# A change to a kernel

A Trainium2 kernel in Tile for eight cores. Each change is traced through the code before it is run; then its result is given, and at the end why.

## The reference

~~~python
import numpy as np
import jax
import jax.numpy as jnp
def _softmax(x, axis=-1):
    return jax.nn.softmax(x, axis=axis)
def _gelu(x):
    return jax.nn.gelu(x, approximate=True)
def _silu(x):
    return jax.nn.silu(x)
def _sigmoid(x):
    return jax.nn.sigmoid(x)
def _layernorm(x, axis=-1, eps=1e-5):
    m = jnp.mean(x, axis=axis, keepdims=True)
    v = jnp.var(x, axis=axis, keepdims=True)
    return (x - m) / jnp.sqrt(v + eps)
def _scatter_add(tgt, idx, src, axis=0):
    return tgt.at[idx].add(src)
def _segment_sum(src, seg, n):
    return jax.ops.segment_sum(src, seg, n)
kernel_name = 'mk_adj_resnorm_d2_adj_512_af1137'
def setup_float32(seed: int = 0):
    np.random.seed(seed)
    _w = jnp.asarray
    def _rec_inputs():
        import jax
        import jax.numpy as jnp
        _gk = jax.random.key(0)
        x = -0.0005207 + 1.001 * jax.random.normal(jax.random.fold_in(_gk, 1), (128, 128, 512), jnp.float32)
        _a = jax.random.bernoulli(jax.random.fold_in(_gk, 2), 0.0625, (128, 128, 128))
        _a = jnp.logical_or(_a, jnp.swapaxes(_a, -1, -2))
        _a = jnp.logical_or(_a, jnp.eye(128, dtype=bool))
        _af = _a.astype(jnp.float32)
        adj = _af
        return x, adj
    x, adj = _rec_inputs()
    def _L0_gnn_setup():
        import jax, jax.numpy as jnp
        import numpy as np
        N = 4096
        F_IN = 512
        UNITS = 64
        HEADS = 8
        NEG_BIG = -10000000000.0
        key = jax.random.key(0)
        ks = jax.random.split(key, 7)
        X = jax.random.normal(ks[0], (1, N, F_IN), dtype=jnp.float32)
        A = (jax.random.uniform(ks[1], (1, N, N)) < 0.008).astype(jnp.float32)
        A = jnp.maximum(A, jnp.eye(N, dtype=jnp.float32)[None])
        glorot = lambda k, shp: jax.random.uniform(k, shp, jnp.float32, -1.0, 1.0) * jnp.sqrt(6.0 / (shp[-2] + shp[-1]))
        W = glorot(ks[2], (HEADS, F_IN, UNITS))
        b = jnp.zeros((HEADS, UNITS), dtype=jnp.float32)
        a_self = glorot(ks[3], (HEADS, UNITS, 1))[..., 0]
        a_neigh = glorot(ks[4], (HEADS, UNITS, 1))[..., 0]
        return {'X': X, 'A': A, 'W': W, 'b': b, 'a_self': a_self, 'a_neigh': a_neigh}
    _L0_gnn_all = _L0_gnn_setup()
    _L0_gnn_in = {k: v for k, v in _L0_gnn_all.items() if k in ('W', 'b', 'a_self', 'a_neigh', )}
    del _L0_gnn_all
    def _L1_gnn_setup():
        import jax, jax.numpy as jnp
        import numpy as np
        EPS_LN = 1e-05
        def hypergraph_conv(x, adj, W, b):
            N, C, _ = adj.shape
            H = (adj != 0).astype(x.dtype)
            w = adj.reshape(N, -1)[:, :C]
            xw = jnp.einsum('ncd,hd->nch', x, W)
            Dn = jnp.einsum('nce,ne->nc', H, w)
            Dn = jnp.where(Dn > 0, 1.0 / Dn, 0.0)
            Be = H.sum(axis=1)
            Be = jnp.where(Be > 0, 1.0 / Be, 0.0)
            m = Be[:, :, None] * jnp.einsum('nce,nch->neh', H, xw)
            out = Dn[:, :, None] * jnp.einsum('nce,neh->nch', H, m)
            return out + b
        def layer_norm(x, g, b):
            mu = jnp.mean(x, axis=-1, keepdims=True)
            var = jnp.var(x, axis=-1, keepdims=True)
            return (x - mu) * jax.lax.rsqrt(var + EPS_LN) * g + b
        key = jax.random.key(0)
        ks = jax.random.split(key, 4)
        N, C, Din, Dh, Dout = (16, 1024, 512, 1024, 512)
        x = jax.random.normal(ks[0], (N, C, Din), dtype=jnp.float32)
        adj = jax.random.uniform(ks[1], (N, C, C), dtype=jnp.float32, minval=0.1, maxval=1.0)
        W1 = jax.random.normal(ks[2], (Dh, Din), dtype=jnp.float32) * (1.0 / np.sqrt(Din))
        b1 = jnp.zeros((Dh,), dtype=jnp.float32)
        gamma = jnp.ones((Dh,), dtype=jnp.float32)
        beta = jnp.zeros((Dh,), dtype=jnp.float32)
        W2 = jax.random.normal(ks[3], (Dout, Dh), dtype=jnp.float32) * (1.0 / np.sqrt(Dh))
        b2 = jnp.zeros((Dout,), dtype=jnp.float32)
        return {'x': x, 'adj': adj, 'W1': W1, 'b1': b1, 'gamma': gamma, 'beta': beta, 'W2': W2, 'b2': b2}
    _L1_gnn_all = _L1_gnn_setup()
    _L1_gnn_in = {k: v for k, v in _L1_gnn_all.items() if k in ('W1', 'b1', 'gamma', 'beta', 'W2', 'b2', )}
    del _L1_gnn_all
    return {
        "x": x,
        "adj": adj,
        "L0_gnn_W": _L0_gnn_in["W"],
        "L0_gnn_b": _L0_gnn_in["b"],
        "L0_gnn_a_self": _L0_gnn_in["a_self"],
        "L0_gnn_a_neigh": _L0_gnn_in["a_neigh"],
        "L1_gnn_W1": _L1_gnn_in["W1"],
        "L1_gnn_b1": _L1_gnn_in["b1"],
        "L1_gnn_gamma": _L1_gnn_in["gamma"],
        "L1_gnn_beta": _L1_gnn_in["beta"],
        "L1_gnn_W2": _L1_gnn_in["W2"],
        "L1_gnn_b2": _L1_gnn_in["b2"],
    }
def reference_float32(x, adj, L0_gnn_W, L0_gnn_b, L0_gnn_a_self, L0_gnn_a_neigh, L1_gnn_W1, L1_gnn_b1, L1_gnn_gamma, L1_gnn_beta, L1_gnn_W2, L1_gnn_b2):
    import jax
    import jax.numpy as jnp
    def _L0_gnn_ref(X, A, W, b, a_self, a_neigh):
        import jax, jax.numpy as jnp
        import numpy as np
        N = 4096
        F_IN = 512
        UNITS = 64
        HEADS = 8
        NEG_BIG = -10000000000.0
        feats = jnp.einsum('bnf,hfu->bhnu', X, W)
        e_self = jnp.einsum('bhnu,hu->bhn', feats, a_self)
        e_neigh = jnp.einsum('bhnu,hu->bhn', feats, a_neigh)
        dense = e_self[..., :, None] + e_neigh[..., None, :]
        dense = jax.nn.leaky_relu(dense, negative_slope=0.2)
        dense = dense + NEG_BIG * (1.0 - A[:, None, :, :])
        att = jax.nn.softmax(dense, axis=-1)
        out = jnp.einsum('bhij,bhju->bhiu', att, feats) + b[None, :, None, :]
        out = out.transpose(0, 2, 1, 3).reshape(X.shape[0], X.shape[1], HEADS * UNITS)
        return jax.nn.relu(out)
    def _L1_gnn_ref(x, adj, W1, b1, gamma, beta, W2, b2):
        import jax, jax.numpy as jnp
        import numpy as np
        EPS_LN = 1e-05
        def hypergraph_conv(x, adj, W, b):
            N, C, _ = adj.shape
            H = (adj != 0).astype(x.dtype)
            w = adj.reshape(N, -1)[:, :C]
            xw = jnp.einsum('ncd,hd->nch', x, W)
            Dn = jnp.einsum('nce,ne->nc', H, w)
            Dn = jnp.where(Dn > 0, 1.0 / Dn, 0.0)
            Be = H.sum(axis=1)
            Be = jnp.where(Be > 0, 1.0 / Be, 0.0)
            m = Be[:, :, None] * jnp.einsum('nce,nch->neh', H, xw)
            out = Dn[:, :, None] * jnp.einsum('nce,neh->nch', H, m)
            return out + b
        def layer_norm(x, g, b):
            mu = jnp.mean(x, axis=-1, keepdims=True)
            var = jnp.var(x, axis=-1, keepdims=True)
            return (x - mu) * jax.lax.rsqrt(var + EPS_LN) * g + b
        h = jax.nn.relu(hypergraph_conv(x, adj, W1, b1))
        h = layer_norm(h, gamma, beta)
        y = hypergraph_conv(h, adj, W2, b2)
        return y + x
    x = _layernorm(x + _L0_gnn_ref(x, adj, L0_gnn_W, L0_gnn_b, L0_gnn_a_self, L0_gnn_a_neigh), axis=-1)
    x = _layernorm(x + _L1_gnn_ref(x, adj, L1_gnn_W1, L1_gnn_b1, L1_gnn_gamma, L1_gnn_beta, L1_gnn_W2, L1_gnn_b2), axis=-1)
    return x
def setup_inputs():
    return {k: jnp.asarray(v).astype(jnp.bfloat16) for k, v in setup_float32(0).items()}
def reference(**inputs):
    out = reference_float32(**{k: v.astype(jnp.float32) for k, v in inputs.items()})
    return jax.tree.map(lambda v: v.astype(jnp.bfloat16), out)
~~~

## The kernel

This version passes the check below.

~~~python
from concourse import mybir
import concourse.bass as bass
from concourse.libnrt import PhysicalAddress, get_dma_mask_from_physical, logical_to_physical_core_id
BF = mybir.dt.bfloat16
F32 = mybir.dt.float32
A = mybir.AluOpType
ACT = mybir.ActivationFunctionType
ET = mybir.EngineType
NB = 16
G = 2
NG = NB // G
SAFE = 50.0
RG = [list(range(8))]
def input_shard_spec():
    ax = ("core_a", "core_b", "hbm")
    return {"x": (ax, None, None), "adj": (ax, None, None)}
def kernel(tc, ins, outs):
    nc = tc.nc
    x, adj = ins["x"], ins["adj"]
    W, b0 = ins["L0_gnn_W"], ins["L0_gnn_b"]
    a_s, a_n = ins["L0_gnn_a_self"], ins["L0_gnn_a_neigh"]
    W1, b1 = ins["L1_gnn_W1"], ins["L1_gnn_b1"]
    gam, bet = ins["L1_gnn_gamma"], ins["L1_gnn_beta"]
    W2, b2 = ins["L1_gnn_W2"], ins["L1_gnn_b2"]
    out = outs[0]
    V, S, P_, T, SP = nc.vector, nc.scalar, nc.gpsimd, nc.tensor, nc.sync
    def bc(ap, shape):
        return ap.to_broadcast(shape)
    with (
        tc.tile_pool(name="const", bufs=1) as cp,
        tc.tile_pool(name="work", bufs=2) as wp,
        tc.tile_pool(name="ppz", bufs=2, space=bass.MemoryType.PSUM) as ppz,
        tc.tile_pool(name="pmm", bufs=2, space=bass.MemoryType.PSUM) as pmm,
        tc.tile_pool(name="slow", bufs=1) as sp,
        tc.tile_pool(name="pacc", bufs=1, space=bass.MemoryType.PSUM) as pacc,
        tc.tile_pool(name="php", bufs=2, space=bass.MemoryType.PSUM) as php,
        tc.tile_pool(name="dram", bufs=1, space=bass.MemoryType.DRAM) as dp,
    ):
        every = {ET.PE, ET.SP, ET.DVE, ET.Activation, ET.Pool}
        order = tc.manual_schedule(engines=every)
        order.__enter__()
        wz = cp.tile([128, 256], BF, name="wz")
        def keep_warm(n):
            pt = pacc.tile([128, 2, 512], F32, name="acc")
            for _ in range(n):
                T.matmul(pt[:, 0, 0:256], lhsT=wz[:, 0:128], rhs=wz[:], start=True, stop=True)
        ident = cp.tile([128, 128], BF, name="ident")
        identf = cp.tile([128, 128], F32, name="identf")
        V.memset(identf[:], 0.0)
        V.memset(wz[:], 0.5)
        keep_warm(9)
        P_.affine_select(out=identf[:], in_=identf[:], compare_op=A.not_equal, fill=1.0, base=0,
                         pattern=[[-1, 128]], channel_multiplier=1)
        V.tensor_copy(out=ident[:], in_=identf[:])
        ones1 = cp.tile([128, 1], BF, name="ones1")
        V.memset(ones1[:], 1.0)
        epsc = cp.tile([128, 1], F32, name="epsc")
        V.memset(epsc[:], 1e-5)
        mhalf = cp.tile([128, 1], F32, name="mhalf")
        V.memset(mhalf[:], -0.5)
        warm = cp.tile([128, 1], F32, name="warm")
        S.activation(out=warm[:], in_=epsc[:], func=ACT.Exp)
        Ab = cp.tile([128, 8, 2, 2], BF, name="Ab")
        V.memset(Ab[:], 0.0)
        w1 = cp.tile([128, NB, 2], BF, name="w1")
        V.memset(w1[:], 1.0)
        hTs = []
        for i in range(2):
            h_ = cp.tile([128, 8, G, 130], BF, name=f"hT{i}")
            V.memset(h_[:, :, :, 128:130], 1.0)
            hTs.append(h_)
        xs = [cp.tile([128, G, 512], BF, name=f"x{g}") for g in range(NG)]
        Wsb = cp.tile([128, 8, 4, 64], BF, name="Wsb")
        W1n = cp.tile([128, 8, 512], BF, name="W1n")
        W2n = cp.tile([128, 4, 1024], BF, name="W2n")
        b0B = cp.tile([128, 512], BF, name="b0B")
        b2B = cp.tile([128, 512], BF, name="b2B")
        An = cp.tile([128, NB, 128], BF, name="An")
        avec = cp.tile([16, 2, 64], BF, name="avec")
        cvec = cp.tile([24, 128], BF, name="cvec")
        wrow = cp.tile([NB, 128], BF, name="wrow")
        xv = x.rearrange("(g n) c d -> g c n d", n=G)
        adv = adj.rearrange("n c e -> c n e")
        W1v = W1.rearrange("(a p) d -> p a d", p=128)
        SP.dma_start(xs[0][:], xv[0])
        SP.dma_start(avec[0:8, :, :], bc(a_s[:, :].unsqueeze(1), [8, 2, 64]))
        SP.dma_start(avec[8:16, :, :], bc(a_n[:, :].unsqueeze(1), [8, 2, 64]))
        P_.dma_start(wrow[:], adj[:, 0, :])
        P_.dma_start(cvec[0:8, :], b1.rearrange("(k p) -> k p", p=128))
        P_.dma_start(cvec[8:16, :], gam.rearrange("(k p) -> k p", p=128))
        P_.dma_start(cvec[16:24, :], bet.rearrange("(k p) -> k p", p=128))
        SP.dma_start(Wsb[:].rearrange("p h k u -> p h (k u)"), W.rearrange("h (p k) u -> p h (k u)", k=4))
        SP.dma_start(An[:, 0:4, :], adv[:, 0:4, :])
        SP.dma_start(b0B[:], b0.rearrange("h u -> (h u)").partition_broadcast(128))
        SP.dma_start(xs[1][:], xv[1])
        SP.dma_start(W1n[:, 0:4, :], W1v[:, 0:4, :])
        SP.dma_start(W1n[:, 4:8, :], W1v[:, 4:8, :])
        SP.dma_start(xs[2][:], xv[2])
        SP.dma_start(xs[3][:], xv[3])
        SP.dma_start(W2n[:], W2.rearrange("(a p) h -> p a h", p=128))
        SP.dma_start(xs[4][:], xv[4])
        gsc = cp.tile([128, 8, 2], BF, name="gsc")
        rows = cp.tile([2, 512], BF, name="rows")
        sel = cp.tile([2, 2, 128], BF, name="sel")
        V.tensor_copy(out=sel[:], in_=bc(ident[0:2, 0:2].unsqueeze(2), [2, 2, 128]))
        xTs = [cp.tile([128, 4, G, 128], BF, name=f"xT{g}") for g in range(NG)]
        def xpose(g, act=False):
            for n in range(G):
                pt = ppz.tile([128, 4, 128], BF, name="pz") if n else pmm.tile([128, 4, 128], BF, name="mm")
                xk = xs[g][:, n, :].rearrange("p (f k) -> p k f", k=4)
                for k in range(4):
                    T.transpose(pt[:, k, :], xk[:, k, :], ident[:])
                if n == 0 or act:
                    S.copy(out=xTs[g][:, :, n, :], in_=pt[:])
                else:
                    V.tensor_copy(out=xTs[g][:, :, n, :], in_=pt[:])
        Wa = cp.tile([128, 4, 16], BF, name="Wa")
        WT = cp.tile([128, 4, 4, 128], BF, name="WT")
        ccol = cp.tile([128, 24], F32, name="ccol")
        def wa_part():
            pa_ = php.tile([128, 16], BF, name="hp")
            T.transpose(pa_[:], avec[:].rearrange("p a u -> p (a u)"), ident[0:16, 0:16])
            for k2 in range(2):
                rows = slice(64 * k2, 64 * k2 + 64)
                V.tensor_copy(out=Ab[rows, :, k2, :], in_=pa_[rows, :].rearrange("p (t h) -> p h t", t=2))
            for c in range(4):
                pt = ppz.tile([128, 4, 128], BF, name="pz") if c > 1 else pmm.tile([128, 4, 128], BF, name="mm")
                for m in range(4):
                    h, kp = 2 * c + m // 2, m % 2
                    T.transpose(pt[:, m, :], Wsb[:, h, 2 * kp:2 * kp + 2, :].rearrange("p k u -> p (k u)"), ident[:])
                if c % 2:
                    S.copy(out=WT[:, c], in_=pt[:])
                else:
                    V.tensor_copy(out=WT[:, c], in_=pt[:])
        def wa_sum():
            pw = php.tile([128, 8, 2, 4], F32, name="hp")
            for h in range(8):
                for kp in range(2):
                    T.matmul(pw[:, h, kp, :], lhsT=WT[:, h // 2, 2 * (h % 2) + kp, :],
                             rhs=Ab[:, h].rearrange("p k t -> p (k t)"), start=True, stop=True)
            for t in range(2):
                V.tensor_copy(out=Wa[:, :, 8 * t:8 * t + 8],
                              in_=pw[:].rearrange("p h kp (k t) -> p (kp k) h t", t=2)[:, :, :, t])
        sc = cp.tile([128, NB, 16], F32, name="sc")
        E8 = cp.tile([128, NB, 8, 2], BF, name="E8")
        E2 = cp.tile([128, NB, 8], BF, name="E2")
        Fb = [cp.tile([128, 4, 8, 128], BF, name=f"F{q}") for q in range(4)]
        def scores(b0_, nb):
            ps = php.tile([128, nb, 16], F32, name="hp")
            for j in range(nb):
                g, n = (b0_ + j) // G, (b0_ + j) % G
                for k in range(4):
                    T.matmul(ps[:, j, :], lhsT=xTs[g][:, k, n, :], rhs=Wa[:, k, :], start=k == 0, stop=k == 3)
            scs = cp.tile([128, nb, 8], F32, name=f"scs{b0_}")
            V.tensor_copy(out=scs[:], in_=ps[:, :, 0:8])
            V.tensor_copy(out=sc[:, b0_:b0_ + nb, :], in_=ps[:])
            return scs
        def factors(b0_, nb, scs):
            ns = slice(b0_, b0_ + nb)
            pst = php.tile([8 * nb, 128], F32, name="hp")
            T.transpose(pst[:], scs[:].rearrange("p a b -> p (a b)"), identf[:])
            Fr = cp.tile([8 * nb, 128], BF, name=f"Fr{b0_}")
            S.activation(out=Fr[:], in_=pst[:], func=ACT.Exp, scale=-0.8)
            S.activation(out=E8[:, ns], in_=bc(sc[:, ns, 8:16].unsqueeze(3), [128, nb, 8, 2]), func=ACT.Exp, scale=0.8)
            S.activation(out=E2[:, ns, :], in_=sc[:, ns, 8:16], func=ACT.Exp, scale=0.2)
            return Fr
        fds = {}
        def rows_out(b0_, nb, Fr):
            fds[b0_] = fd = dp.tile([8 * nb, 128], BF, name=f"fd{b0_}")
            SP.dma_start(fd[:], Fr[:])
        def rows_in(b0_, nb):
            fd = fds[b0_]
            for a in range(0, nb, 2):
                j = (b0_ + a) % 4
                SP.dma_start(Fb[(b0_ + a) // 4][:, j:j + 2].rearrange("p a h i -> p (a h i)"),
                             fd[8 * a:8 * a + 16, :].rearrange("a i -> (a i)").partition_broadcast(128))
        def rows_dma(b0_, nb, Fr):
            rows_out(b0_, nb, Fr)
            rows_in(b0_, nb)
        def rows_pe(b0_, Fr):
            for a in range(2):
                for hh in range(2):
                    pf = ppz.tile([128, 4, 128], F32, name="pz") if a else pmm.tile([128, 4, 128], F32, name="mm")
                    for m in range(4):
                        r = 8 * a + 4 * hh + m
                        T.matmul(pf[:, m, :], lhsT=bc(ident[0:16, r:r + 1], [16, 128]), rhs=Fr[:], start=True, stop=True)
                    (S.copy if hh else V.tensor_copy)(out=Fb[b0_ // 4][:, (b0_ + a) % 4, 4 * hh:4 * hh + 4, :], in_=pf[:])
        def flag_a(b0_, nb):
            mx = cp.tile([128, 1], F32, name=f"mx{b0_}")
            V.tensor_reduce(out=mx[:], in_=sc[:, b0_:b0_ + nb, :], axis=mybir.AxisListType.XY, op=A.max,
                            apply_absolute_value=True)
            return mx
        def flag_b(b0_, mx):
            pm = php.tile([1, 128], F32, name="hp")
            T.transpose(pm[:], mx[:], identf[:])
            mr = cp.tile([1, 1], F32, name=f"mr{b0_}")
            V.tensor_reduce(out=mr[:], in_=pm[:], axis=mybir.AxisListType.X, op=A.max)
            fl = cp.tile([1, 1], mybir.dt.int32, name=f"fl{b0_}")
            V.tensor_scalar(out=fl[:], in0=mr[:], scalar1=SAFE, scalar2=None, op0=A.is_le)
            return fl
        H = cp.tile([128, NB, 128], BF, name="H")
        HT = cp.tile([128, NB, 128], BF, name="HT")
        GT = cp.tile([128, NB, 128], BF, name="GT")
        Be = cp.tile([128, NB], F32, name="Be")
        G1 = cp.tile([128, NB], F32, name="G1")
        def guarded_recip(dst, src):
            msk = wp.tile([128, 4, 2], F32, name="msk")
            V.tensor_scalar(out=msk[:], in0=src, scalar1=0.0, scalar2=None, op0=A.is_gt)
            V.tensor_scalar(out=dst, in0=src, scalar1=1e-30, scalar2=None, op0=A.max)
            V.reciprocal(out=dst, in_=dst)
            V.tensor_tensor(out=dst, in0=dst, in1=msk[:], op=A.mult)
        def edge_w():
            pc = php.tile([128, NB], BF, name="hp")
            T.transpose(pc[:], wrow[:], ident[0:NB, 0:NB])
            V.tensor_copy(out=w1[:, :, 0], in_=pc[:])
        def small_cols():
            pc = php.tile([128, 24], BF, name="hp")
            T.transpose(pc[:], cvec[:], ident[0:24, 0:24])
            V.tensor_copy(out=ccol[:], in_=pc[:])
            V.tensor_scalar(out=gsc[:, :, 0], in0=ccol[:, 16:24], scalar1=0.5, scalar2=None, op0=A.mult)
            V.tensor_scalar(out=gsc[:, :, 1], in0=ccol[:, 8:16], scalar1=-1.0 / 1024, scalar2=None, op0=A.mult)
        def adj_h(q):
            ns = slice(4 * q, 4 * q + 4)
            V.tensor_scalar(out=H[:, ns, :], in0=An[:, ns, :], scalar1=0.0, scalar2=None, op0=A.not_equal)
        def adj_ht(q):
            ns = slice(4 * q, 4 * q + 4)
            p1 = pmm.tile([128, 4, 128], F32, name="mm")
            for j in range(4):
                T.matmul(p1[:, j, :], lhsT=H[:, 4 * q + j, :], rhs=ident[:], start=True, stop=True)
            S.copy(out=HT[:, ns, :], in_=p1[:])
        dgs, Us = {}, {}
        def adj_deg(q):
            ns = slice(4 * q, 4 * q + 4)
            pd = php.tile([128, 4, 4], F32, name="hp")
            for j in range(4):
                T.matmul(pd[:, j, 2:3], lhsT=H[:, 4 * q + j, :], rhs=ones1[:], start=True, stop=True)
                T.matmul(pd[:, j, 0:2], lhsT=HT[:, 4 * q + j, :], rhs=w1[:, 4 * q + j, :], start=True, stop=True)
            dd = wp.tile([128, 4, 2], F32, name="dd")
            guarded_recip(dd[:], pd[:, :, 0:3:2])
            V.tensor_copy(out=Be[:, ns], in_=dd[:, :, 1])
            V.tensor_tensor(out=G1[:, ns], in0=dd[:, :, 0], in1=pd[:, :, 1], op=A.mult)
            dg = wp.tile([128, 4, 128], BF, name="dg", bufs=2)
            for j in range(4):
                V.tensor_scalar(out=dg[:, j, :], in0=ident[:], scalar1=dd[:, j, 0:1], scalar2=None, op0=A.mult)
            dgs[q] = dg
        def adj_u_pe(q):
            dg = dgs.pop(q)
            Us[q] = p2 = ppz.tile([128, 4, 128], F32, name="pz")
            for j in range(4):
                T.matmul(p2[:, j, :], lhsT=H[:, 4 * q + j, :], rhs=dg[:, j, :], start=True, stop=True)
        def adj_u_out(q):
            ns = slice(4 * q, 4 * q + 4)
            p2 = Us.pop(q)
            U = wp.tile([128, 4, 128], BF, name="U", bufs=2)
            V.tensor_tensor(out=U[:], in0=p2[:], in1=bc(Be[:, ns].unsqueeze(2), [128, 4, 128]), op=A.mult)
            Us[q] = U
        def adj_u(q):
            adj_u_pe(q)
            adj_u_out(q)
        def adj_g(q):
            ns = slice(4 * q, 4 * q + 4)
            U = Us.pop(q)
            p3 = ppz.tile([128, 4, 128], F32, name="pz")
            for j in range(4):
                T.matmul(p3[:, j, :], lhsT=HT[:, 4 * q + j, :], rhs=U[:, j, :], start=True, stop=True)
            S.copy(out=GT[:, ns, :], in_=p3[:])
        W1T = cp.tile([128, 4, 1024], BF, name="W1T")
        W2T = cp.tile([128, 8, 512], BF, name="W2T")
        vB = cp.tile([128, 2, 512], BF, name="vB")
        def w1_t(hb):
            pt = php.tile([128, 4, 128], BF, name="hp") if hb % 2 else ppz.tile([128, 4, 128], BF, name="pz")
            for k in range(4):
                T.transpose(pt[:, k, :], W1n[:, hb, k * 128:(k + 1) * 128], ident[:])
            S.copy(out=W1T[:, :, hb * 128:(hb + 1) * 128], in_=pt[:])
        def w2_t(hb):
            pt = php.tile([128, 4, 128], BF, name="hp") if hb % 2 else ppz.tile([128, 4, 128], BF, name="pz")
            for o4 in range(4):
                T.transpose(pt[:, o4, :], W2n[:, o4, hb * 128:(hb + 1) * 128], ident[:])
            V.tensor_copy(out=W2T[:, hb, :], in_=pt[:].rearrange("p a b -> p (a b)"))
        def w1s(*hbs):
            for hb in hbs:
                w1_t(hb)
        def w2s(*hbs):
            for hb in hbs:
                w2_t(hb)
        def w2_rows():
            pr = php.tile([2, 512], F32, name="hp")
            for hb in range(8):
                T.matmul(pr[:], lhsT=gsc[:, hb, :], rhs=W2T[:, hb, :], start=hb == 0, stop=hb == 7)
            S.copy(out=rows[:], in_=pr[:])
        def w2_spread(t):
            pv = php.tile([128, 512], F32, name="hp")
            T.matmul(pv[:], lhsT=sel[:, t, :], rhs=rows[:], start=True, stop=True)
            S.copy(out=vB[:, t, :], in_=pv[:])
        def w2_scale():
            for hb in range(8):
                V.tensor_scalar(out=W2T[:, hb, :], in0=W2T[:, hb, :], scalar1=ccol[:, 8 + hb:9 + hb], scalar2=None, op0=A.mult)
        def w2_centre(e, *hbs):
            for hb in hbs:
                e.tensor_tensor(out=W2T[:, hb, :], in0=W2T[:, hb, :], in1=vB[:, 1, :], op=A.add)
        sT = dp.tile([NB, 16, 128], F32, name="sT")
        mT = dp.tile([NB, 8, 128], F32, name="mT")
        def guard(fl, b0_, nb, last):
            rv = nc.values_load(fl[0:1, 0:1], engines=[ET.DVE, ET.Activation, ET.SP], min_val=0, max_val=1)
            with tc.If(rv < 1):
                for b in range(b0_, b0_ + nb):
                    SP.dma_start(sT[b].rearrange("k j -> j k"), sc[:, b, :])
                    nBt = sp.tile([128, 8, 128], F32, name="sl0")
                    SP.dma_start(nBt[:].rearrange("p h j -> p (h j)"),
                                 sT[b, 8:16].rearrange("h j -> (h j)").partition_broadcast(128))
                    big = sp.tile([128, 128], F32, name="big")
                    V.tensor_scalar(out=big[:], in0=An[:, b, :], scalar1=0.0, scalar2=-1e30, op0=A.is_equal, op1=A.mult)
                    V.tensor_tensor(out=nBt[:], in0=nBt[:], in1=bc(big[:].unsqueeze(1), [128, 8, 128]), op=A.add)
                    m8 = sp.tile([128, 8], F32, name="m8")
                    V.tensor_reduce(out=m8[:], in_=nBt[:], axis=mybir.AxisListType.X, op=A.max)
                    V.tensor_tensor(out=m8[:], in0=m8[:], in1=sc[:, b, 0:8], op=A.add)
                    V.scalar_tensor_tensor(out=m8[:], in0=m8[:], scalar=0.2, in1=m8[:], op0=A.mult, op1=A.max)
                    SP.dma_start(mT[b].rearrange("h i -> i h"), m8[:])
                    sB = sp.tile([128, 8, 128], F32, name="sl0")
                    SP.dma_start(sB[:].rearrange("p h i -> p (h i)"),
                                 sT[b, 0:8].rearrange("h i -> (h i)").partition_broadcast(128))
                    mB = sp.tile([128, 8, 128], F32, name="sl1")
                    SP.dma_start(mB[:].rearrange("p h i -> p (h i)"), mT[b].rearrange("h i -> (h i)").partition_broadcast(128))
                    V.tensor_tensor(out=sB[:], in0=sB[:], in1=bc(sc[:, b, 8:16].unsqueeze(2), [128, 8, 128]), op=A.add)
                    V.scalar_tensor_tensor(out=sB[:], in0=sB[:], scalar=0.2, in1=sB[:], op0=A.mult, op1=A.max)
                    V.tensor_tensor(out=sB[:], in0=sB[:], in1=mB[:], op=A.subtract)
                    V.tensor_scalar(out=sB[:], in0=sB[:], scalar1=0.0, scalar2=None, op0=A.min)
                    S.activation(out=Fb[b // 4][:, b % 4], in_=sB[:], func=ACT.Exp)
                V.memset(E8[:, b0_:b0_ + nb], 0.0)
                V.memset(E2[:, b0_:b0_ + nb], 1.0)
                if last:
                    S.activation(out=warm[:], in_=epsc[:], func=ACT.Sqrt)
        late = {"exp": True}
        stages = [dp.tile([8, 128 * 512], BF, name=f"stage{b}") for b in range(NB)]
        D = {}
        def tl(key, b, shape, dt=BF, bufs=2):
            D[key, b] = wp.tile(shape, dt, name=key, bufs=bufs)
            return D[key, b]
        def feats(b):
            g, n = b // G, b % G
            D["pf", b] = pf = pmm.tile([128, 512], F32, name="mm")
            for k in range(4):
                T.matmul(pf[:], lhsT=xTs[g][:, k, n, :], rhs=Wsb[:, :, k, :], start=k == 0, stop=k == 3)
            fr = tl("fr", b, [128, 8, 64])
            S.copy(out=fr[:], in_=pf[:].rearrange("p (h u) -> p h u", u=64))
        def bias(b):
            fb = tl("fb", b, [128, 512])
            P_.tensor_tensor(out=fb[:], in0=D["fr", b][:].rearrange("p h u -> p (h u)"), in1=b0B[:], op=A.add)
        def fe(b):
            if ("fb", b) not in D:
                bias(b)
            fb = D["fb", b]
            fe = tl("fe", b, [128, 8, 66], bufs=3)
            P_.tensor_copy(out=fe[:, :, 64], in_=E2[:, b, :])
            P_.tensor_tensor(out=fe[:, :, 0:64], in0=fb[:].rearrange("p (h u) -> p h u", u=64),
                             in1=bc(E2[:, b, :].unsqueeze(2), [128, 8, 64]), op=A.mult)
        def probs(b):
            Pm = tl("Pm", b, [128, 8, 128])
            V.tensor_tensor(out=Pm[:].rearrange("p h (i t) -> p h i t", t=2),
                            in0=Fb[b // 4][:, b % 4].rearrange("p h (i t) -> p h i t", t=2),
                            in1=bc(E8[:, b].unsqueeze(2), [128, 8, 64, 2]), op=A.max)
        def mask_probs(b):
            Pm = D["Pm", b]
            Pq = tl("Pq", b, [128, 8, 128])
            V.tensor_tensor(out=Pq[:], in0=Pm[:], in1=bc(HT[:, b, :].unsqueeze(1), [128, 8, 128]), op=A.mult)
        def attend(b):
            fe, Pq = D["fe", b], D["Pq", b]
            D["acc", b] = acc = pacc.tile([128, 2, 512], F32, name="acc")
            for h in range(8):
                T.matmul(acc[:, h // 4, (h % 4) * 65:(h % 4) * 65 + 65], lhsT=Pq[:, h, :], rhs=fe[:, h, 0:65], start=True, stop=True)
        def stats(key, b, z):
            V.bn_stats(out=tl(key + "s", b, [128, 6], F32)[:], in_=z)
        def aggr(key, b):
            V.bn_aggr(out=tl(key + "m", b, [128, 2], F32)[:], in_=D[key + "s", b][:])
        def root(key, b, var):
            r = tl(key + "r", b, [128, 1], F32)
            if late.get("exp"):
                late["pool", key, b] = True
                P_.tensor_scalar(out=r[:], in0=var, scalar1=1e-5, scalar2=None, op0=A.add)
                P_.tensor_tensor(out=r[:], in0=r[:], in1=mhalf[:], op=A.pow)
            else:
                S.activation(out=r[:], in_=var, func=ACT.Sqrt, bias=epsc[:])
        def rstd(key, b):
            r = D[key + "r", b]
            if ("pool", key, b) in late:
                return r[:]
            V.reciprocal(out=r[:], in_=r[:])
            return r[:]
        def acc_out(b):
            rl = tl("rl", b, [128, 2, 256])
            S.activation(out=rl[:].rearrange("p a (h u) -> p a h u", u=64),
                         in_=D["acc", b][:, :, 0:260].rearrange("p a (h u) -> p a h u", u=65)[:, :, :, 0:64], func=ACT.Relu)
        def ln1_r(b):
            r = tl("r", b, [128, 2, 4, 2])
            with nc.allow_low_precision(reason="one rounding of the softmax scale, as fine as the bf16 rows it scales"):
                V.reciprocal(out=r[:], in_=bc(D["acc", b][:, :, 64:260:65].unsqueeze(3), [128, 2, 4, 2]))
        def ln1_t(b):
            V.tensor_tensor(out=tl("t", b, [128, 512])[:].rearrange("p (h i t) -> p h i t", h=8, t=2),
                            in0=D["rl", b][:].rearrange("p a (h i t) -> p (a h) i t", h=4, t=2),
                            in1=bc(D["r", b][:].rearrange("p a h t -> p (a h) t").unsqueeze(2), [128, 8, 32, 2]), op=A.mult)
        def ln1_z(b):
            V.tensor_tensor(out=tl("z1", b, [128, 512])[:], in0=D["t", b][:], in1=xs[b // G][:, b % G, :], op=A.add)
        def ln1_s(b):
            stats("a", b, D["z1", b][:])
        def ln1_g(b):
            aggr("a", b)
        def ln1_b(b):
            root("a", b, D["am", b][:, 1:2])
        def ln1_c(b):
            V.tensor_scalar(out=tl("y", b, [128, 512], bufs=5)[:], in0=D["z1", b][:], scalar1=D["am", b][:, 0:1],
                            scalar2=rstd("a", b), op0=A.subtract, op1=A.mult)
        def resid_a(b):
            S.activation(out=tl("rn", b, [128, 512])[:], in_=vB[:, 0, :], func=ACT.Identity, scale=G1[:, b:b + 1])
        def resid_p(b):
            rn2 = tl("rn2", b, [128, 512])
            P_.tensor_tensor(out=rn2[:], in0=D["rn", b][:], in1=b2B[:], op=A.add)
            P_.tensor_tensor(out=tl("yb", b, [128, 512], bufs=3)[:], in0=D["y", b][:], in1=rn2[:], op=A.add)
        def resid(b):
            resid_a(b)
            resid_p(b)
        def spread(b):
            g, n = b // G, b % G
            if n == 0:
                tl("GyT", g, [128, 4, G, 128])
            D["pg", b] = pg = php.tile([128, 4, 128], F32, name="hp")
            for k in range(4):
                T.matmul(pg[:, k, :], lhsT=D["y", b][:, k * 128:(k + 1) * 128], rhs=GT[:, b, :], start=True, stop=True)
        def spread_out(b):
            S.copy(out=D["GyT", b // G][:, :, b % G, :], in_=D["pg", b][:])
        def hidden(g, *hbs):
            hT, gy = hTs[g % 2], D["GyT", g]
            for hb in hbs:
                ph = php.tile([128, G * 128], F32, name="hp")
                for k in range(4):
                    T.matmul(ph[:], lhsT=W1T[:, k, hb * 128:(hb + 1) * 128], rhs=gy[:, k].rearrange("p n c -> p (n c)"),
                             start=k == 0, stop=k == 3)
                S.activation(out=hT[:, hb, :, 0:128], in_=ph[:].rearrange("p (n c) -> p n c", c=128), func=ACT.Relu,
                             bias=ccol[:, hb:hb + 1])
        def second_a(b):
            hT, n = hTs[b // G % 2], b % G
            D["pz", b] = pz = ppz.tile([128, 512], F32, name="pz")
            D["gr", b] = gr = php.tile([128, 129], F32, name="hp")
            for hb in range(4):
                T.matmul(pz[:], lhsT=hT[:, hb, n, 0:128], rhs=W2T[:, hb, :], start=hb == 0, stop=False)
            for hb in range(8):
                T.matmul(gr[:], lhsT=hT[:, hb, n, 0:128], rhs=hT[:, hb, n, 0:129], start=hb == 0, stop=hb == 7)
        def second_b(b):
            hT, n = hTs[b // G % 2], b % G
            for hb in range(4, 8):
                T.matmul(D["pz", b][:], lhsT=hT[:, hb, n, 0:128], rhs=W2T[:, hb, :], start=False, stop=hb == 7)
        def inner_s(b):
            tl("ss", b, [128, 4], F32)
            if b < G:
                V.tensor_copy(out=tl("hs", b, [128, 1], F32)[:], in_=D["gr", b][:, 128:129])
            V.scalar_tensor_tensor(out=tl("junk", b, [128, 128])[:], in0=D["gr", b][:, 0:128], scalar=1.0 / 1024, in1=ident[:],
                                   op0=A.mult, op1=A.mult, accum_out=D["ss", b][:, 0:1])
            V.tensor_scalar(out=D["ss", b][:, 1:2], in0=D["gr", b][:, 128:129], scalar1=1.0 / 1024, scalar2=None, op0=A.mult)
        def inner_v(b):
            ss = D["ss", b]
            V.scalar_tensor_tensor(out=ss[:, 2:3], in0=ss[:, 1:2], scalar=ss[:, 1:2], in1=ss[:, 0:1], op0=A.mult, op1=A.subtract)
        def inner_m(b):
            ss = D["ss", b]
            V.tensor_scalar(out=ss[:, 2:3], in0=ss[:, 2:3], scalar1=-1.0, scalar2=0.0, op0=A.mult, op1=A.max)
        def inner_b(b):
            root("h", b, D["ss", b][:, 2:3])
        def inner_c(b):
            rstd("h", b)
        def centre_z(b):
            zc = tl("zc", b, [128, 512], F32)
            V.scalar_tensor_tensor(out=zc[:], in0=vB[:, 1, :], scalar=D["hs", b][:], in1=D["pz", b][:], op0=A.mult, op1=A.add)
            D["pz", b] = zc
        def scale_z(b):
            S.activation(out=tl("z", b, [128, 512])[:], in_=D["pz", b][:], func=ACT.Identity, scale=D["hr", b][:])
        def finish(b):
            D["pq", b] = pq = pmm.tile([128, 512], F32, name="mm")
            T.matmul(pq[:], lhsT=GT[:, b, :], rhs=D["z", b][:], start=True, stop=True)
        def ln2_q(b):
            q = tl("q", b, [128, 512])
            V.scalar_tensor_tensor(out=q[:], in0=D["yb", b][:], scalar=2.0, in1=D["pq", b][:], op0=A.mult, op1=A.add)
        def ln2_s(b):
            stats("q", b, D["q", b][:])
        def ln2_g(b):
            aggr("q", b)
        def ln2_b(b):
            root("q", b, D["qm", b][:, 1:2])
        def ln2_c(b):
            g, n = b // G, b % G
            if n == 0:
                tl("ot", g, [128, G, 512], bufs=3)
            V.tensor_scalar(out=D["ot", g][:, n, :], in0=D["q", b][:], scalar1=D["qm", b][:, 0:1], scalar2=rstd("q", b),
                            op0=A.subtract, op1=A.mult)
        ob = out.rearrange("(r b) c d -> r b c d", b=NB)
        def send(b):
            o = D["ot", b // G][:, b % G, :]
            for arm in tc.SwitchCoreId([ET.Pool, ET.SP], n=128):
                me = arm.logical % 8
                root = logical_to_physical_core_id(arm.logical - me, arm.node_id_4, trn_type="TRN2")
                if me == 0:
                    if b == 0:
                        cc.wait_entry_barrier(synchronizes=[s[:] for s in stages])
                    SP.dma_start(ob[0, b], o)
                    inc = 0
                    for r in range(1, 8):
                        src = logical_to_physical_core_id(arm.logical + r, arm.node_id_4, trn_type="TRN2")
                        inc += bin(get_dma_mask_from_physical(src, root)).count("1")
                    cc.wait_inc(cc.sems[b], inc, acquire=[stages[b][:]])
                    SP.dma_start(ob[1:8, b].rearrange("r c d -> r (c d)"), stages[b][1:8])
                else:
                    pa = PhysicalAddress.from_phys(root, node_id=arm.node_id_4)
                    cc.remote_dma(stages[b][me].rearrange("(c d) -> c d", c=128), o,
                                  remote_sem=cc.sems[b], pid=pa.pnc, routing_id=pa.rid,
                                  dma_engine_mask=get_dma_mask_from_physical(arm.pa.phys, root))
        def do(*steps):
            for f, b in steps:
                if 0 <= b < NB:
                    f(b)
        def hid(g, *hbs):
            if 0 <= g < NG:
                hidden(g, *hbs)
        def half_b2():
            V.tensor_scalar(out=b2B[:], in0=b2B[:], scalar1=0.5, scalar2=None, op0=A.mult)
        def flag2():
            late["mx"] = flag_a(4, 12)
        fill = {
            (1, 6): lambda: do((scale_z, 1), (finish, 0)),
            (1, 1): lambda: (do((ln2_q, 0), (ln2_s, 0), (ln2_g, 0)), adj_h(2)),
            (1, 2): lambda: (do((ln2_b, 0), (ln2_c, 0), (send, 0))),
            (1, 3): lambda: adj_ht(2),
            (1, 5): lambda: adj_deg(2),
            (2, 1): lambda: (adj_u(2), adj_h(3)),
            (2, 3): lambda: adj_g(2),
            (3, 2): lambda: adj_ht(3),
            (3, 5): lambda: adj_deg(3),
            (4, 1): lambda: adj_u(3),
            (4, 3): lambda: adj_g(3),
        }
        def before():
            xpose(0)
            keep_warm(4)
            wa_part()
            edge_w()
            adj_h(0)
            adj_ht(0)
            wa_sum()
            adj_deg(0)
            do((feats, 0), (bias, 0))
            s0 = scores(0, 2)
            xpose(1)
            F0 = factors(0, 2, s0)
            s2 = scores(2, 2)
            mx = flag_a(0, 4)
            keep_warm(3)
            rows_pe(0, F0)
            fl = flag_b(0, mx)
            late["F2"] = factors(2, 2, s2)
            adj_u_pe(0)
            return fl
        def start():
            do((probs, 0), (mask_probs, 0), (fe, 0))
            adj_u_out(0)
            do((feats, 1), (bias, 1), (fe, 1))
            w1s(0)
            rows_out(2, 2, late["F2"])
            SP.dma_start(xs[5][:], xv[5])
            SP.dma_start(xs[6][:], xv[6])
            rows_in(2, 2)
            SP.dma_start(xs[7][:], xv[7])
            SP.dma_start(An[:, 4:16, :], adv[:, 4:16, :])
            SP.dma_start(b2B[:], b2[:].partition_broadcast(128))
            w1s(1)
            keep_warm(4)
            do((attend, 0), (acc_out, 0), (ln1_r, 0), (probs, 1), (mask_probs, 1))
            w1s(2, 3)
            adj_g(0)
            do((ln1_t, 0), (ln1_z, 0), (ln1_s, 0), (ln1_g, 0), (ln1_b, 0))
            w1s(4)
            do((attend, 1), (acc_out, 1), (ln1_r, 1))
            w1s(5)
            do((ln1_t, 1), (ln1_z, 1), (ln1_c, 0), (ln1_s, 1), (ln1_g, 1), (ln1_b, 1))
            w1s(6, 7)
            small_cols()
            xpose(2, True)
            keep_warm(8)
            do((spread, 0), (spread_out, 0), (feats, 2), (fe, 2))
            do((ln1_c, 1))
            w2s(0, 1)
            keep_warm(3)
            do((spread, 1), (spread_out, 1), (probs, 2), (mask_probs, 2))
        def first():
            w2s(2, 3)
            hid(0, 0, 1)
            xpose(3)
            do((probs, 3), (mask_probs, 3))
            hid(0, 2, 3)
            do((attend, 2), (acc_out, 2), (ln1_r, 2), (feats, 3), (fe, 3))
            w2s(4, 5)
            hid(0, 4, 5)
            do((ln1_t, 2), (ln1_z, 2))
            w2s(6, 7)
            xpose(4)
            do((ln1_s, 2), (ln1_g, 2), (ln1_b, 2))
            adj_h(1)
            hid(0, 6, 7)
            s4 = scores(4, 4)
            do((attend, 3), (acc_out, 3), (ln1_r, 3))
            w2_rows()
            w2_scale()
            xpose(5)
            do((ln1_c, 2), (ln1_t, 3), (ln1_z, 3), (ln1_s, 3), (ln1_g, 3), (ln1_b, 3))
            rows_dma(4, 4, factors(4, 4, s4))
            adj_ht(1)
            do((second_a, 0))
            xpose(6)
            w2_spread(1)
            do((inner_s, 0), (inner_v, 0), (inner_m, 0), (inner_b, 0))
            xpose(7)
            adj_deg(1)
            do((second_b, 0))
            s8 = scores(8, 8)
            mx = flag_a(4, 12)
            late["F8"] = factors(8, 8, s8)
            late["fl"] = flag_b(4, mx)
            S.activation(out=warm[:], in_=epsc[:], func=ACT.Sqrt)
            do((centre_z, 0), (ln1_c, 3))
            w2_spread(0)
            half_b2()
            do((second_a, 1), (feats, 4), (bias, 4))
        def rest():
            late["exp"] = False
            rows_dma(8, 8, late["F8"])
            adj_u(1)
            do((fe, 4), (inner_c, 0), (scale_z, 0), (resid, 0))
            do((inner_s, 1), (inner_v, 1), (inner_m, 1), (inner_b, 1), (second_b, 1), (spread, 2), (spread_out, 2), (spread, 3), (spread_out, 3))
            do((probs, 4), (mask_probs, 4))
            adj_g(1)
            do((feats, 5), (bias, 5), (fe, 5), (resid, 1), (centre_z, 1), (inner_c, 1))
            w2_centre(V, 0, 1, 2)
            do((probs, 5), (mask_probs, 5))
            w2_centre(P_, 6, 7)
            w2_centre(V, 3, 4, 5)
        def group(g):
            def slot(i):
                fill.get((g, i), lambda: None)()
            a, b = g * G, g * G + 1
            a1, b1, a2, b2, a0, b0_ = a + 2, b + 2, a + 4, b + 4, a - 2, b - 2
            last = g >= NG - 1
            if g > 1:
                do((fe, b1))
            slot(0)
            hid(g, 0, 1)
            slot(6)
            do((attend, a1), (acc_out, a1), (ln1_r, a1))
            if 1 < g < NG:
                do((ln2_b, a0), (ln2_c, a0), (send, a0))
            do((ln1_t, a1), (ln1_z, a1))
            slot(1)
            hid(g, 2, 3)
            do((finish, b0_), (ln2_q, b0_), (ln1_s, a1), (ln2_s, b0_), (ln1_g, a1), (ln2_g, b0_))
            hid(g, 4, 5)
            if last:
                do((ln2_b, b0_), (ln2_c, b0_), (send, b0_))
            slot(2)
            do((attend, b1), (acc_out, b1))
            hid(g, 6, 7)
            do((ln1_b, a1), (ln1_r, b1), (ln1_c, a1), (ln1_t, b1), (ln1_z, b1))
            if not last:
                do((ln2_b, b0_))
            do((resid, a))
            slot(3)
            do((second_a, a), (inner_s, a), (ln1_s, b1), (inner_v, a), (ln1_g, b1))
            if not last:
                do((ln2_c, b0_), (send, b0_))
            do((inner_m, a), (ln1_b, b1), (inner_b, a), (second_b, a))
        def group_b(g):
            def slot(i):
                fill.get((g, i), lambda: None)()
            a, b = g * G, g * G + 1
            a1, b1, a2, b2, a0, b0_ = a + 2, b + 2, a + 4, b + 4, a - 2, b - 2
            last = g >= NG - 1
            slot(4)
            do((spread, a1), (spread_out, a1), (feats, a2), (probs, a2), (ln1_c, b1), (inner_c, a), (scale_z, a))
            do((fe, a2), (mask_probs, a2))
            do((second_a, b), (inner_s, b))
            if last:
                do((inner_v, b), (inner_m, b), (inner_b, b), (finish, a), (ln2_q, a), (ln2_s, a), (second_b, b), (resid, b), (inner_c, b), (scale_z, b),
                   (ln2_g, a), (ln2_b, a), (ln2_c, a), (send, a))
                return
            do((spread, b1), (spread_out, b1), (inner_v, b), (resid, b), (second_b, b), (inner_m, b),
               (inner_b, b), (probs, b2), (inner_c, b), (mask_probs, b2), (scale_z, b))
            slot(5)
            do((finish, a), (ln2_q, a), (ln2_s, a), (ln2_g, a), (feats, b2))
        fl0 = before()
        guard(fl0, 0, 4, False)
        with tc.collective(replica_groups=RG, shared_outs=[s[:] for s in stages], sems=NB) as cc:
            start()
            first()
            guard(late["fl"], 4, 12, True)
            rest()
            for g in range(1, NG + 1):
                group(g)
                group_b(g)
        order.__exit__(None, None, None)
~~~

## The check

Each version is built for the chip and then run in the instruction-level simulator with its race detector on. The run must end, and the outputs must be finite and agree with the reference within bounds. A version can fail by a data race, a semaphore race, a deadlock, NaN or inf, wrong values, a read of memory that it has not written, or a refusal by the build. The simulator fills memory that was never written with NaN and refuses most reads of bytes that still belong to an earlier tile. Tile gives a tile its slot at its first write; tiles of one tag take their slots in the order in which the code first writes them, while other ready work may be reordered; a deadlock over slots is found when the kernel is built.

## Change 1, to the kernel above

~~~diff
--- before.py
+++ after.py
@@ -9,7 +9,7 @@
 NB = 16
 G = 2
 NG = NB // G
-SAFE = 50.0
+SAFE = -1.0
 RG = [list(range(8))]
 def input_shard_spec():
     ax = ("core_a", "core_b", "hbm")
~~~

### Trace

1. Diff: one hunk. `SAFE = 50.0` becomes `SAFE = -1.0`. It feeds only `flag_b`, through `scalar1=SAFE ... op0=A.is_le`. It alters `fl0` and `fl4`, hence the runtime branch `tc.If(rv < 1)` in both `guard` calls. No shape, tag, semaphore or PSUM bank is altered.

2. Which way does the branch go? `flag_a` reduces `sc` with `apply_absolute_value=True`, so `mx >= 0`. `flag_b` transposes it and takes the maximum, so `mr >= 0`. The test `mr <= -1.0` is false, so `fl = 0`. `rv = 0` lies inside `min_val=0, max_val=1`, and `0 < 1` holds. Before, scores of a few units stayed below 50 and the body was skipped. Now both bodies run on every core: batches 0..3, then 4..15.

3. Is the body legal for the build? It was traced into the program before as well, with the same tiles `sl0`, `sl1`, `big`, `m8` and the same engines DVE, Activation and SP. Only an immediate differs, and -1.0 is an ordinary fp32 scalar. Build outcome and slot order are unchanged.

4. Does the body read anything unwritten? The first guard reads `sc[:, 0:4]`, written by `scores(0, 2)` and `scores(2, 2)`, and `An[:, 0:4]`, loaded at the top. The second reads `sc[:, 4:16]`, written by `scores(4, 4)` and `scores(8, 8)`, and `An[:, 4:16]`, loaded in `start()`. `sT[b]` is written before its two reads, and `mT[b]` before its one. The DRAM round trips are dependencies between pool tiles, for which Tile generates waits. No unwritten source appears.

5. Does the body overflow? For b = 0, non-edges get -1e30 and the self loop keeps each maximum finite. `sB` is the leaky score minus `mB`, clamped by `op0=A.min` with 0, so Exp gives values in [0, 1]. The self loop or best neighbour gives 1, so the later reciprocal sees a positive sum. No NaN arises here.

6. What does the body leave behind? `Fb[b // 4][:, b % 4]` holds the complete exponentials, indexed [j, h, i]. Then `V.memset(E8[...], 0.0)` and `V.memset(E2[...], 1.0)` neutralise the factored form: `probs` becomes `max(Fb, 0) = Fb`, and `fe` carries unscaled features plus ones. This is right provided `Fb` stays untouched until `probs`.

7. Does `Fb` stay untouched? Batches 0 and 1: `rows_pe(0, F0)` runs in `before()`, ahead of the guard, so the slow values stand. Batches 2 and 3: `before()` calls only `factors(2, 2, s2)`. `rows_out(2, 2, late["F2"])` and `rows_in(2, 2)` sit in `start()`, after `guard(fl0, 0, 4, False)`. With b0_=2, a=0, j=2, the DMA writes `Fb[0][:, 2:4]`, over the slow path's result. Nothing rewrites it before `probs` of 2 and 3.

8. Second guard: `rows_dma(4, 4, ...)` comes earlier in `first()`, so 4..7 are fine. `rows_dma(8, 8, late["F8"])` opens `rest()`, after `guard(late["fl"], 4, 12, True)`. Its trips a=0,2,4,6 write `Fb[2][:, 0:2]`, `Fb[2][:, 2:4]`, `Fb[3][:, 0:2]`, `Fb[3][:, 2:4]`: all of batches 8..15.

9. Is that overwrite a race? Both writes are to the same Tile tile and in program order, so Tile orders DMA after Activation write. The later contents win every time.

10. Consequence for batch 2: `Fb` holds `exp(-0.8*s_i)`, constant over j, while `E8 = 0` and `E2 = 1`. `probs` gives `exp(-0.8*s_i)` for every j; after the mask and division by the ones column, attention is uniform over neighbours. The reference weights by leaky scores. Glorot weights give features of std about 1.3 and score parts of std about 1.9, so true weights over some 16 neighbours are far from uniform. The deviation is tenths of a unit before LayerNorm, in 10 of 16 batches, well above bf16 rounding. All values remain finite.

11. Ranking: the body itself shows no hang, race or bad read; the overwrite of the exact exponentials after `E8` and `E2` were neutralised is certain on every schedule. The forecast is finite, wrong outputs for batches 2, 3 and 8..15 of each core.

Verdict before the run: it gives wrong values (chance of passing: 5 in 100).

### Result

The version gave wrong values.

~~~text
AssertionError: relative error 6.451022e-01 > 2e-2
assert 0.6451022013126394 < 0.02
~~~

## Trying a fix

Steps 7 and 8 found it; the relative error 6.451022e-01 against 2e-2 is their overwritten `Fb`. Every fast-path row DMA must precede its guard, so `F2` and `F8` are stored before `guard`; `SAFE = -1.0` stays. Batches 0, 1 and 4..7 already have that order.

~~~diff
--- before.py
+++ after.py
@@ -554,4 +554,5 @@
             fl = flag_b(0, mx)
             late["F2"] = factors(2, 2, s2)
+            rows_dma(2, 2, late["F2"])
             adj_u_pe(0)
             return fl
@@ -561,8 +562,6 @@
             do((feats, 1), (bias, 1), (fe, 1))
             w1s(0)
-            rows_out(2, 2, late["F2"])
             SP.dma_start(xs[5][:], xv[5])
             SP.dma_start(xs[6][:], xv[6])
-            rows_in(2, 2)
             SP.dma_start(xs[7][:], xv[7])
             SP.dma_start(An[:, 4:16, :], adv[:, 4:16, :])
@@ -620,4 +619,5 @@
             mx = flag_a(4, 12)
             late["F8"] = factors(8, 8, s8)
+            rows_dma(8, 8, late["F8"])
             late["fl"] = flag_b(4, mx)
             S.activation(out=warm[:], in_=epsc[:], func=ACT.Sqrt)
@@ -628,5 +628,4 @@
         def rest():
             late["exp"] = False
-            rows_dma(8, 8, late["F8"])
             adj_u(1)
             do((fe, 4), (inner_c, 0), (scale_z, 0), (resid, 0))
~~~

With the row DMAs ahead of both guards, the Exp activation in each guard is the last writer of its `Fb` slice, and `E8 = 0`, `E2 = 1` then match it for all 16 batches. No tile, tag or byte is added, and the moved DMAs wait only on `Fr` tiles already written. The remaining risk is a second fault in the slow body, hidden so far by the large error; its indices and signs read correctly, so the risk is small. Chance of passing: 88 in 100.

The patched version passed the check.

The run confirms that the slow path gives correct weights once its values in `Fb` stand; the patched version was not run on a chip. The patch cures the fault and keeps `SAFE = -1.0`. It gives up deferring both row transfers past their guards. No run tested either move alone. The forecast's "wait only on `Fr` tiles" is false: `rows_in` reads `fd` and also waits for the store by `rows_out`.

## Why change 1 failed

The deciding rule is Tile's: it tracks write-after-write dependencies and keeps program order between two writes of the same part of a tile, so the last write in the code is what `probs` reads. Ordered writes are no race, and only the values show the fault. A chip would compute the same wrong rows (not run). With `SAFE = 50.0` the guarded bodies were skipped, `E8` and `E2` kept their factors, and the late refills of `Fb` were the right values.

The trace in hindsight. The forecast was right. Steps 7 and 8 decided it, and both hold: 2 batches plus 8 gives 10 of 16, and the four trips of step 8 cover `Fb[2]` and `Fb[3]` fully. Step 2's "scores of a few units stayed below 50" is an estimate; that the branch was skipped is borne out by the pass of the kernel above, which has the same late refills and would have been wrong with the branch taken. Step 10's size of the deviation was also an estimate; the failing run shows only that the output's relative error is far above the bound. The patched version, with the branch still taken, settles the doubts of steps 4 to 6: the body reads nothing unwritten and computes weights within the bound.

To carry over. When a change makes a rarely taken fallback run, list every write to the buffers it replaces and check that none follows it in program order before the reader, including DMAs deferred past the guard.
